# A change to a kernel

A Trainium2 kernel in raw Bass. Each change is traced through the code before it is run; then its result is given, and at the end why.

## The inputs

From the reference program:

~~~python
kernel_name = 'mk_seq_preln_d1_jaxref_r8_bb622b'
_drawn_inputs = setup_inputs
def setup_inputs(seed: int=0):
    np.random.seed(seed)
    _w = jnp.asarray
    def _L0_attn_setup():
        import jax, jax.numpy as jnp
        import numpy as np
        B, S, D, H = (4, 256, 128, 16)
        HD = D // H
        LN_EPS = 1e-05
        KERN_EPS = 1e-06
        def kernel_func(q, k):
            scores = jnp.einsum('bhqd,bhkd->bhqk', q, k) / jnp.sqrt(jnp.asarray(HD, q.dtype))
            w = jax.nn.relu(scores)
            return w / (jnp.sum(w, axis=-1, keepdims=True) + KERN_EPS)
        key = jax.random.key(seed)
        k1, k2, k3 = jax.random.split(key, 3)
        scale = 1.0 / np.sqrt(D)
        return {'x': jax.random.normal(k1, (B, S, D), dtype=jnp.float32), 'w_qkv': jax.random.normal(k2, (D, 3 * D), dtype=jnp.float32) * scale, 'w_out': jax.random.normal(k3, (D, D), dtype=jnp.float32) * scale, 'b_out': jnp.zeros((D,), dtype=jnp.float32), 'gamma': jnp.ones((D,), dtype=jnp.float32), 'beta': jnp.zeros((D,), dtype=jnp.float32)}
    _L0_attn_in = _L0_attn_setup()
    def _L0_ffn_setup():
        import jax, jax.numpy as jnp
        import numpy as np
        INPUT_SIZE = 128
        OUTPUT_SIZE = 128
        key = jax.random.key(seed)
        kx, kt, kp, ktn, kpn = jax.random.split(key, 5)
        x = jax.random.normal(kx, (8, 256, INPUT_SIZE), dtype=jnp.float32)
        theta = jax.random.normal(kt, (INPUT_SIZE, OUTPUT_SIZE), dtype=jnp.float32) * 0.02
        phi = jax.random.normal(kp, (INPUT_SIZE, OUTPUT_SIZE), dtype=jnp.float32) * 0.02
        theta_noise = jax.random.normal(ktn, (INPUT_SIZE, OUTPUT_SIZE), dtype=jnp.float32) * 0.01
        phi_noise = jax.random.normal(kpn, (INPUT_SIZE, OUTPUT_SIZE), dtype=jnp.float32) * 0.01
        return {'x': x, 'theta': theta, 'phi': phi, 'theta_noise': theta_noise, 'phi_noise': phi_noise}
    _L0_ffn_in = _L0_ffn_setup()
    _d = {'L0_attn_x': _L0_attn_in['x'], 'L0_attn_w_qkv': _L0_attn_in['w_qkv'], 'L0_attn_w_out': _L0_attn_in['w_out'], 'L0_attn_b_out': _L0_attn_in['b_out'], 'L0_attn_gamma': _L0_attn_in['gamma'], 'L0_attn_beta': _L0_attn_in['beta'], 'L0_ffn_theta': _L0_ffn_in['theta'], 'L0_ffn_phi': _L0_ffn_in['phi'], 'L0_ffn_theta_noise': _L0_ffn_in['theta_noise'], 'L0_ffn_phi_noise': _L0_ffn_in['phi_noise']}
    _x0 = _d['L0_attn_x']
    _d['L0_attn_x'] = jax.random.normal(jax.random.fold_in(jax.random.key(seed), 1), (1, 2048, 128), dtype=_x0.dtype)
    del _x0
    return _d
def setup_inputs(seed=0):
    import zlib
    import numpy as np
    out = dict(_drawn_inputs(seed))
    spreads = {'L0_attn_b_out': (0.0, 0.1), 'L0_attn_gamma': (1.0, 0.2), 'L0_attn_beta': (0.0, 0.1)}
    factors = {'L0_ffn_theta': 8.0, 'L0_ffn_theta_noise': 8.0}
    for name, (base, spread) in spreads.items():
        noise = np.random.default_rng([zlib.crc32(name.encode()), seed]).standard_normal(out[name].shape)
        drawn = base * np.exp(spread * noise) if base else spread * noise
        out[name] = jnp.asarray(drawn.astype(out[name].dtype))
    for name, factor in factors.items():
        out[name] = (out[name] * factor).astype(out[name].dtype)
    return out
~~~

## The kernel

This version passes the check below. Parts that the changes do not touch are left out, as marked.

~~~python
import math
from contextlib import ExitStack
import concourse.bass as bass
from concourse import mybir
F32 = mybir.dt.float32
F32R = mybir.dt.float32r
ALU = mybir.AluOpType
ACT = mybir.ActivationFunctionType
P = 128
S, D, H = 2048, 128, 16
HD = D // H
NT = S // P
TPC = 4
NC = NT // TPC
CW = TPC * P
G = 4
HPG = H // G
VW = 32
STEPS = G * NT
W_STEPS = 4
WARM_UP = 12
TAIL_WARM_UP = 20
PSUM_PAIRS = 3
LN_EPS = 1e-5
DEN_EPS = 1e-6 * math.sqrt(HD)
TWO_PI = 2 * math.pi
ROUND = 1.5 * 2.0**23
TWO_PI_PARTS = (6.28125, 0.0019340515136718750, TWO_PI - 6.28125 - 0.0019340515136718750)
PI_BELOW = 3.1415925
NORM_SEQ = 2
POST_SEQ = 7
class Own:
    def __init__(self, engine, sem, base=0):
        self.engine, self.sem, self.base, self.n = engine, sem, base, 0
# ... lines 35 to 37 left out
    def wait(self):
        self.engine.wait_ge(self.sem, self.base + self.n)
# ... lines 40 to 42 left out
def block_kernel(nc, x, w_qkv, w_out, b_out, gamma, beta, theta, phi, theta_noise, phi_noise, out):
    x_v = x.rearrange("o (p t) d -> p (o t) d", p=P)
    out_v = out.rearrange("o (p t) d -> p (o t) d", p=P)
    ctx = ExitStack()
    with ctx:
        def sb(name, shape, dt=F32):
            return ctx.enter_context(nc.sbuf_tensor(name, shape, dt))
        def sem(name):
            return ctx.enter_context(nc.semaphore(name))
        ident = sb("ident", [P, P])
        x_sb = sb("x_sb", [P, NT, D])
        xn = sb("xn", [P, NT, D])
        x_beta = sb("x_beta", [P, NT, D])
        xT = sb("xT", [P, NT * P])
        wqkv_sb = sb("wqkv_sb", [P, 3 * D])
        w3 = sb("w3", [P, 3, D])
        wout_sb = sb("wout_sb", [P, D])
        bout_b = sb("bout_b", [P, D])
        gamma_b = sb("gamma_b", [P, D])
        beta_b = sb("beta_b", [P, D])
        k_hi = sb("k_hi", [P, S], F32R)
        k_lo = sb("k_lo", [P, S], F32R)
        q_hi = sb("q_hi", [P, S], F32R)
        q_lo = sb("q_lo", [P, S], F32R)
        k_rep = sb("k_rep", [P, G, S], F32R)
        q_rep = sb("q_rep", [P, G, CW], F32R)
# ... lines 69 to 85 left out
        mv = sb("mv", [P, NT, 2])
        inv_var = sb("inv_var", [P, NT])
        rstd = sb("rstd", [P, NT])
# ... lines 89 to 93 left out
        rs_p = sb("rs_p", [P, TPC])
        sc = [ctx.enter_context(nc.psum_tensor(f"sc{i}", [P, 2, CW], F32)) for i in range(PSUM_PAIRS)]
        pv = [ctx.enter_context(nc.psum_tensor(f"pv{i}", [P, CW], F32)) for i in range(2)]
        xT_bank = [sc[0][:, 0, :], sc[0][:, 1, :], pv[1][:, :], pv[1][:, :]]
        k_bank = [sc[1][:, 0, :], sc[1][:, 1, :], pv[1][:, :], pv[1][:, :]]
        v_bank = [sc[2][:, 0, :], pv[0][:, :], pv[1][:, :], pv[1][:, :]]
        q_bank = [pv[0][:, :], pv[0][:, :], pv[1][:, :], pv[0][:, :]]
        x_loaded = [sem(f"x_loaded{c}") for c in range(NC)]
        wqkv_loaded = sem("wqkv_loaded")
        consts_loaded = sem("consts_loaded")
        angles_loaded = sem("angles_loaded")
        ident_zero = sem("ident_zero")
        ident_ready = sem("ident_ready")
        w3_ready = sem("w3_ready")
# ... lines 108 to 112 left out
        xn_ready = sem("xn_ready")
        xT_done = sem("xT_done")
        xT_ready = sem("xT_ready")
        k_done = sem("k_done")
        q_done = sem("q_done")
        v_done = sem("v_done")
        k_hi_ready = sem("k_hi_ready")
        k_lo_ready = sem("k_lo_ready")
        q_hi_ready = sem("q_hi_ready")
        q_lo_ready = sem("q_lo_ready")
        v_ready = sem("v_ready")
        k0_loaded = [sem(f"k0_loaded{c}") for c in range(NC)]
        k_loaded = [None] + [sem(f"k_loaded{g}") for g in range(1, G)]
        q_first = sem("q_first")
        q_loaded = [sem(f"q_loaded{g}") for g in range(G)]
        x_centred = sem("x_centred")
        xb_ready = sem("xb_ready")
        trig_own = sem("trig_own")
# ... lines 131 to 156 left out
        mag_ready = sem("mag_ready")
        x2_ready = sem("x2_ready")
        stored = sem("stored")
        def chunk(c):
            return bass.ds(c * TPC, TPC)
        class Part:
            def __init__(self, j, half=None):
                self.j, self.half = j, half
                self.n = j if half is None else j + half
# ... lines 166 to 174 left out
            def sl(self):
                return slice(self.lo, self.lo + self.tiles)
            def cols(self):
                return slice(self.lo * P, (self.lo + self.tiles) * P)
            def all(self):
                return range(self.lo, self.lo + self.tiles)
            def rows(self):
                return bass.ds(self.j * TPC + self.lo, self.tiles)
# ... lines 183 to 187 left out
        def row(v, d):
            return v[:, :].unsqueeze(1).to_broadcast([P, d, D])
        with nc.Block() as block:
            @block.sync
            def _(sp):
                def replicate_q(c, g):
                    for j in range(4):
                        src = q_lo if j % 2 else q_hi
                        sp.dma_start(
                            q_rep[j:P:4, g, :].bitcast(F32),
                            src[32 * g:32 * g + 32, bass.ds(c * CW, CW)].bitcast(F32),
                        ).then_inc(q_loaded[g], 16)
                def replicate_k(g, lo, n, done, parts=range(4)):
                    for j in parts:
                        src = k_lo if j // 2 else k_hi
                        sp.dma_start(
                            k_rep[j:P:4, g, lo:lo + n].bitcast(F32),
                            src[32 * g:32 * g + 32, lo:lo + n].bitcast(F32),
                        ).then_inc(done, 16)
                def store(part):
                    sp.wait_ge(x2_ready, part.n + 1 if part.half is None else part.j + 2 * part.half + 2)
                    sp.dma_start(out_v[:, part.rows(), :], x2[:, part.sl(), :]).then_inc(stored, 16)
                def next_queries(c, g):
                    if isinstance(c, int):
                        sp.wait_ge(q_lo_ready, c + 2)
                    for s in scores:
                        sp.wait_ge(s, STEPS * c + NT * (g + 1))
                    replicate_q(c + 1, g)
                sp.dma_start(x_sb[:, 0:TPC, :], x_v[:, 0:TPC, :]).then_inc(x_loaded[0], 16)
                sp.dma_start(wqkv_sb[:, :], w_qkv).then_inc(wqkv_loaded, 16)
                for c in range(1, NC):
                    sp.dma_start(x_sb[:, chunk(c), :], x_v[:, chunk(c), :]).then_inc(x_loaded[c], 16)
                for dst, src in ((bout_b, b_out), (gamma_b, gamma), (beta_b, beta)):
                    sp.dma_start(dst[:, :], src.partition_broadcast(P)).then_inc(consts_loaded, 16)
                sp.dma_start(wout_sb[:, :], w_out).then_inc(consts_loaded, 16)
                for n, src in enumerate((theta, phi, theta_noise, phi_noise)):
                    sp.dma_start(angles[:, n, :], src).then_inc(angles_loaded, 16)
                for c in range(NC):
                    sp.wait_ge(k_hi_ready, c + 1)
                    replicate_k(0, c * CW, CW, k0_loaded[c], (0, 1))
                    sp.wait_ge(k_lo_ready, c + 1)
                    replicate_k(0, c * CW, CW, k0_loaded[c], (2, 3))
                    if c == 0:
                        sp.wait_ge(q_lo_ready, 1)
                        for j in (1, 3):
                            sp.dma_start(q_rep[j:P:4, 0, :].bitcast(F32),
                                         q_lo[0:32, 0:CW].bitcast(F32)).then_inc(q_loaded[0], 16)
                for g in range(1, G):
                    replicate_q(0, g)
                    replicate_k(g, 0, S, k_loaded[g])
# ... lines 238 to 250 left out
            def _(pool):
                nc.gpsimd.memset(ident[:, :], 0.0).then_inc(ident_zero, 1)
                pool.wait_ge(ident_zero, 1)
                nc.gpsimd.affine_select(out=ident[:, :], in_=ident[:, :], compare_op=ALU.not_equal, fill=1.0,
                                        base=0, pattern=[[-1, P]], channel_multiplier=1).then_inc(ident_ready, 1)
                pool.wait_ge(wqkv_loaded, 16)
                for n in range(3):
                    src = wqkv_sb[:, :].rearrange("p (h c d) -> p c h d", h=H, c=3)[:, n]
                    nc.gpsimd.tensor_copy(w3[:, n, :].rearrange("p (h d) -> p h d", h=H), src).then_inc(w3_ready, 1)
                def pad_v(g):
                    heads = slice(HPG * g, HPG * (g + 1))
                    nc.gpsimd.memset(v_sb[:, :, heads, HD + 1:VW], 0.0).then_inc(v_pad, 1)
                    nc.gpsimd.memset(v_sb[:, :, heads, HD:HD + 1], 1.0).then_inc(v_pad, 1)
                def means(c):
                    return mv[:, chunk(c), 0:1].to_broadcast([P, TPC, D])
                def normalise_x(c):
                    pool.wait_ge(rstd_ready, c + 1)
                    nc.gpsimd.tensor_tensor(xn[:, chunk(c), :], x_sb[:, chunk(c), :],
                                            means(c), ALU.subtract).then_inc(centred, 1)
                    pool.wait_ge(centred, c)
                    nc.gpsimd.tensor_tensor(xn[:, chunk(c), :], xn[:, chunk(c), :],
                                            rstd[:, chunk(c)].unsqueeze(2).to_broadcast([P, TPC, D]),
                                            ALU.mult).then_inc(xn_ready, 1)
                pad_v(0)
                normalise_x(1)
                pool.wait_ge(q_hi_ready, 1)
                for j in (0, 2):
                    pool.dma_start(q_rep[j:P:4, 0, :].bitcast(F32), q_hi[0:32, 0:CW].bitcast(F32)).then_inc(q_first, 16)
                normalise_x(2)
                normalise_x(3)
                for g in range(1, G):
                    pad_v(g)
                nc.gpsimd.memset(averager[:, :], 1 / D).then_inc(averager_ready, 1)
                for c in range(NC):
                    nc.gpsimd.tensor_tensor(x_beta[:, chunk(c), :], x_sb[:, chunk(c), :], means(c),
                                            ALU.subtract).then_inc(x_centred, 1)
                pool.wait_ge(consts_loaded, 64)
                pool.wait_ge(xn_ready, NC)
                pool.wait_ge(xT_done, NC)
                for c in range(NC):
                    nc.gpsimd.tensor_tensor(xn[:, chunk(c), :], xn[:, chunk(c), :], row(bout_b, TPC),
                                            ALU.add).then_inc(xb_ready, 1)
                    pool.wait_ge(x_centred, c + 1)
                    nc.gpsimd.tensor_tensor(x_beta[:, chunk(c), :], x_beta[:, chunk(c), :], row(beta_b, TPC),
                                            ALU.add).then_inc(xb_ready, 1)
                def mean_again(part):
                    pool.wait_ge(x1_ready, part.n + 1)
# ... lines 298 to 320 left out
            def _(act):
                def root(c):
                    act.wait_ge(var_ready, c + 1)
                    nc.scalar.activation(rstd[:, chunk(c)], inv_var[:, chunk(c)], ACT.Sqrt).then_inc(rstd_ready, 1)
                def take_xT(c):
                    act.wait_ge(xT_done, c + 1)
                    nc.scalar.copy(xT[:, c * CW:(c + 1) * CW], xT_bank[c]).then_inc(xT_ready, 1)
                def take_k(c):
                    act.wait_ge(k_done, c + 1)
                    nc.scalar.copy(k_hi[:, c * CW:(c + 1) * CW], k_bank[c]).then_inc(k_hi_ready, 1)
                def take_q(c):
                    act.wait_ge(q_done, c + 1)
                    nc.scalar.copy(q_hi[:, c * CW:(c + 1) * CW], q_bank[c]).then_inc(q_hi_ready, 1)
                def take_v(c):
                    act.wait_ge(v_done, c + 1)
                    nc.scalar.copy(v_sb[:, chunk(c), :, 0:HD],
                                   v_bank[c].rearrange("p (t h d) -> p t h d", t=TPC, h=H)).then_inc(v_ready, 1)
                root(0)
                take_xT(0)
                root(1)
                take_k(0)
                take_q(0)
                root(2)
                take_xT(1)
                take_v(0)
                take_k(1)
                root(3)
                def relu_step(c, s):
                    act.wait_ge(scores[0], STEPS * c + s + 1)
                    nc.scalar.activation(w_buf[:, s % W_STEPS, 0:2, :], sc[2 * s % PSUM_PAIRS][:, :, :],
                                         ACT.Relu).then_inc(relu[0], 1)
                def take_pv(m, bank):
                    act.wait_ge(pv_done, m + 1)
                    if not isinstance(m, int) or m > 0:
                        act.wait_ge(pvT_done, m)
# ... lines 356 to 389 left out
                def run_pass(c, hooks):
                    for g in range(G):
                        for k in range(NT):
                            relu_step(c, NT * g + k)
                            if k == 1 and not (isinstance(c, int) and c == 0 and g == 0):
                                take_pv(G * c + g - 1, pv[(g + 1) % 2])
                            for at, hook in hooks:
                                if at == (g, k):
                                    hook()
                run_pass(0, [((0, 0), lambda: take_v(1)), ((0, 0), lambda: take_xT(2)), ((0, 2), lambda: take_xT(3)),
                             ((0, 4), lambda: take_k(2)), ((0, 6), lambda: take_k(3)),
                             ((0, 8), lambda: take_v(2)), ((0, 10), lambda: take_v(3)),
                             ((1, 8), lambda: take_q(1)), ((2, 8), lambda: take_q(2)),
                             ((3, 8), lambda: take_q(3)), ((2, 12), trig), ((3, 3), sqrt_table)])
# ... lines 404 to 417 left out
            @block.vector
            def _(dve):
                own = Own(dve, ln_own)
                def statistics(c):
                    dve.wait_ge(x_loaded[c], 16)
                    for t in range(c * TPC, (c + 1) * TPC):
                        last = nc.vector.bn_stats(stats[:, t, :], x_sb[:, t, :])
                    own(last)
                    for t in range(c * TPC, (c + 1) * TPC):
                        last = nc.vector.bn_aggr(mv[:, t, :], stats[:, t, :])
                    own(last)
                    own(nc.vector.tensor_scalar_add(inv_var[:, chunk(c)], mv[:, chunk(c), 1], LN_EPS))
                    nc.vector.reciprocal(inv_var[:, chunk(c)], inv_var[:, chunk(c)]).then_inc(var_ready, 1)
                def normalise_x(c):
                    dve.wait_ge(rstd_ready, c + 1)
                    for t in range(c * TPC, (c + 1) * TPC):
                        last = nc.vector.tensor_scalar(xn[:, t, :], x_sb[:, t, :], mv[:, t, 0:1], rstd[:, t:t + 1],
                                                       ALU.subtract, ALU.mult)
                    last.then_inc(xn_ready, 1)
                def low_part(lo, hi, hi_ready, lo_ready, c, bank):
                    cols = slice(c * CW, (c + 1) * CW)
                    dve.wait_ge(hi_ready, c + 1)
                    nc.vector.tensor_tensor(lo[:, cols], bank, hi[:, cols].bitcast(F32),
                                            ALU.subtract).then_inc(lo_ready, 1)
                def take_k(c):
                    low_part(k_lo, k_hi, k_hi_ready, k_lo_ready, c, k_bank[c])
                def take_q(c):
                    low_part(q_lo, q_hi, q_hi_ready, q_lo_ready, c, q_bank[c])
                statistics(0)
                normalise_x(0)
                statistics(1)
                statistics(2)
                take_k(0)
                take_q(0)
                statistics(3)
                take_k(1)
                def relu_step(c, s):
                    dve.wait_ge(scores[1], STEPS * c + s + 1)
                    nc.vector.tensor_scalar(w_buf[:, s % W_STEPS, 2:4, :], sc[(2 * s + 1) % PSUM_PAIRS][:, :, :],
                                            0.0, None, ALU.max).then_inc(relu[1], 1)
                def normalise(m, bank, g, tiles=slice(0, TPC), c=None):
                    own = Own(dve, norm_own, NORM_SEQ * m)
                    n = tiles.stop - tiles.start
# ... lines 461 to 470 left out
                def trig_angles(own):
                    both = angles[:, 0:2, :]
                    def add_noise():
                        dve.wait_ge(angles_loaded, 64)
                        own(nc.vector.tensor_tensor(both, both, angles[:, 2:4, :], ALU.add))
                    def in_turns():
                        nc.vector.tensor_scalar(turns[:, 0, :], angles[:, 0, :], 1 / TWO_PI, 0.25, ALU.mult, ALU.add)
                        own(nc.vector.tensor_scalar(turns[:, 1, :], angles[:, 1, :], 1 / TWO_PI, None, ALU.mult))
                    def whole_turns():
                        own(nc.vector.tensor_scalar_add(turns[:, :, :], turns[:, :, :], ROUND))
                        own(nc.vector.tensor_scalar_add(turns[:, :, :], turns[:, :, :], -ROUND))
                    def subtract(part):
                        own(nc.vector.scalar_tensor_tensor(out=both, in0=turns[:, :, :], scalar=-part, in1=both,
                                                           op0=ALU.mult, op1=ALU.add))
                    def clamp():
                        own(nc.vector.tensor_scalar_add(angles[:, 0, :], angles[:, 0, :], math.pi / 2))
                        nc.vector.tensor_scalar(both, both, PI_BELOW, -PI_BELOW, ALU.min,
                                                ALU.max).then_inc(angles_ready, 1)
                    return [add_noise, in_turns, whole_turns,
                            *(lambda part=part: subtract(part) for part in TWO_PI_PARTS), clamp]
# ... lines 491 to 538 left out
                def run_pass(c, hooks):
                    for g in range(G):
                        for k in range(NT):
                            relu_step(c, NT * g + k)
                            if k == 3 and not (isinstance(c, int) and c == 0 and g == 0):
                                normalise(G * c + g - 1, pv[(g + 1) % 2], (g - 1) % G, c=c)
                            for at, hook in hooks:
                                if at == (g, k):
                                    hook()
                own = Own(dve, trig_own)
                run_pass(0, [((0, 4), lambda: take_k(2)), ((0, 6), lambda: take_k(3)),
                             ((1, 8), lambda: take_q(1)), ((2, 8), lambda: take_q(2)),
                             ((3, 8), lambda: take_q(3)), ((3, 13), centre_ffn_w)]
                         + [((1 + n // 8, 9 + n % 8 if n < 7 else n - 7), part)
                            for n, part in enumerate(trig_angles(own))])
                dve.wait_ge(xb_ready, 2 * NC)
                dve.wait_ge(consts_loaded, 64)
                with dve.Fori(1, NC) as c:
                    run_pass(c, after_pass(c - 1))
# ... lines 558 to 579 left out
                        stage(part, 1)
            @block.tensor
            def _(pe):
                def transpose_x(c):
                    pe.wait_ge(xn_ready, c + 1)
                    if c == 3:
                        pe.wait_ge(xT_ready, 3)
                    for t in range(TPC):
                        last = nc.tensor.transpose(xT_bank[c][:, t * P:(t + 1) * P], xn[:, c * TPC + t, :],
                                                   ident[:, :])
                    last.then_inc(xT_done, 1)
                def project_k(c):
                    if c == 2:
                        pe.wait_ge(xT_ready, 4)
                    elif c == 3:
                        pe.wait_ge(k_hi_ready, 3)
                        pe.wait_ge(k_lo_ready, 3)
                    else:
                        pe.wait_ge(xT_ready, c + 1)
                    nc.tensor.matmul(k_bank[c], w3[:, 1, :], xT[:, c * CW:(c + 1) * CW], start=True,
                                     stop=True).then_inc(k_done, 1)
                def project_q(c):
                    if c > 0:
                        pe.wait_ge(normed, c)
                    nc.tensor.matmul(q_bank[c], w3[:, 0, :], xT[:, c * CW:(c + 1) * CW], start=True,
                                     stop=True).then_inc(q_done, 1)
                def project_v(c):
                    if c == 2:
                        pe.wait_ge(k_hi_ready, 4)
                        pe.wait_ge(k_lo_ready, 4)
                    elif c == 3:
                        pe.wait_ge(v_ready, 3)
                    for t in range(TPC):
                        last = nc.tensor.matmul(v_bank[c][:, t * P:(t + 1) * P],
                                                xT[:, (c * TPC + t) * P:(c * TPC + t + 1) * P], w3[:, 2, :],
                                                start=True, stop=True)
                    last.then_inc(v_done, 1)
                def warm_up(n):
                    for _ in range(n):
                        nc.tensor.matmul(pv[0][:, 0:P], ident[:, :], ident[:, :], start=True, stop=True)
                pe.wait_ge(ident_ready, 1)
                warm_up(WARM_UP)
                transpose_x(0)
                pe.wait_ge(w3_ready, 3)
                project_k(0)
                project_q(0)
                project_v(0)
                transpose_x(1)
                project_k(1)
                pe.wait_ge(q_lo_ready, 1)
                warm_up(WARM_UP // 2)
                def score_step(c, s):
                    g, k = divmod(s, NT)
                    first = isinstance(c, int) and c == 0
                    if k == 0:
                        if first and g == 0:
                            pe.wait_ge(q_first, 32)
                            pe.wait_ge(q_loaded[0], 32)
                        else:
                            pe.wait_ge(q_loaded[g], 64 * (c + 1) - (32 if g == 0 else 0))
                    if first and g == 0 and k % TPC == 0:
                        pe.wait_ge(k0_loaded[k // TPC], 64)
                    if first and g > 0 and k == 0:
                        pe.wait_ge(k_loaded[g], 64)
                    for half in range(2):
# ... lines 645 to 652 left out
                        elif buf == 0:
                            pe.wait_ge(xT_ready, 2)
                        elif buf == 1:
                            pe.wait_ge(k_hi_ready, 2)
                            pe.wait_ge(k_lo_ready, 2)
                        else:
                            pe.wait_ge(v_ready, 1)
                        for i in (2 * half, 2 * half + 1):
                            rows = slice(32 * i, 32 * i + 32)
# ... lines 662 to 664 left out
                def value_step(c, s):
                    g, k = divmod(s, NT)
                    first = isinstance(c, int) and c == 0
                    bank = pv[g % 2]
                    if k == 0:
                        if first:
                            pe.wait_ge(v_pad, 2 * (g + 1))
                        if not first or g >= 2:
                            pe.wait_ge(normed, G * c + g - 1)
                        if first and g == 1:
                            pe.wait_ge(v_ready, NC)
                        if first and g >= 2:
                            pe.wait_ge(q_lo_ready, g)
                        if not first and g == 0:
                            pe.wait_ge(q_lo_ready, NC)
                        if not first and g == 1:
                            pe.wait_ge(y_ready, c)
                        if not first and g == 2:
                            pe.wait_ge(sq_ready, 2 * c)
                    if first and g == 0 and k % TPC == 0:
                        pe.wait_ge(v_ready, max(2, k // TPC + 1))
                    for i in (1, 2, 3, 0):
                        if i in (1, 2):
                            pe.wait_ge(relu[i // 2], STEPS * c + s + 1)
                        last = nc.tensor.matmul(bank[32 * i:32 * i + 32, :], v_sb[:, k, HPG * g + i, :],
                                                w_buf[:, s % W_STEPS, i, :], start=(k == 0), stop=(k == NT - 1))
                    if k == NT - 1:
                        last.then_inc(pv_done, 1)
# ... lines 693 to 735 left out
                def run_pass(c, hooks):
                    for s in range(STEPS):
                        score_step(c, s)
                        if s == 0:
                            if isinstance(c, int) and c == 0:
                                project_v(1)
                                transpose_x(2)
                            else:
                                value_step(c - 1, STEPS - 1)
                            continue
                        g, k = divmod(s - 1, NT)
                        if k == 2 and not (isinstance(c, int) and c == 0 and g == 0):
                            transpose_pv(G * c + g - 1, pv[(g + 1) % 2])
                        for at, hook in hooks:
                            if at == (g, k):
                                hook()
                        value_step(c, s - 1)
                run_pass(0, [((0, 1), lambda: transpose_x(3)), ((0, 3), lambda: project_k(2)),
                             ((0, 5), lambda: project_k(3)), ((0, 7), lambda: project_v(2)),
                             ((0, 9), lambda: project_v(3))]
                         + [((c, 7), lambda c=c: project_q(c)) for c in range(1, NC)] + [((3, 11), ffn_means)])
                pe.wait_ge(consts_loaded, 64)
# ... lines 758 to 773 left out
_INS = ["x", "w_qkv", "w_out", "b_out", "gamma", "beta", "theta", "phi", "theta_noise", "phi_noise"]
def kernel(**inputs):
# ... lines 776 to 780 left out
    for name in _INS:
# ... lines 782 to 784 left out
        args.append(nc.dram_tensor(f"{name}_dram", a.shape, mybir.dt.from_np(a.dtype), kind="ExternalInput").ap())
    args.append(nc.dram_tensor("out_dram", (1, S, D), F32, kind="ExternalOutput").ap())
# ... lines 787 to 790 left out
~~~

## The check

Each version is built for the chip and then run in the instruction-level simulator with its race detector on. The run must end, and the outputs must be finite and agree with the reference within bounds. A version can fail by a data race, a semaphore race, a deadlock, NaN or inf, wrong values, a read of memory that it has not written, or a refusal by the build. The simulator fills memory that was never written with NaN and refuses most reads of bytes that still belong to an earlier tile.

## Change 1, to the kernel above

~~~diff
--- before.py
+++ after.py
@@ -56,6 +56,10 @@
         xT = sb("xT", [P, NT * P])
         wqkv_sb = sb("wqkv_sb", [P, 3 * D])
         w3 = sb("w3", [P, 3, D])
+        w_rep = sb("w_rep", [P, 2, P])
+        k_head = sb("k_head", [P, CW], F32R)
+        q_head = sb("q_head", [P, CW], F32R)
+        low_rows = sb("low_rows", [P, 2])
         wout_sb = sb("wout_sb", [P, D])
         bout_b = sb("bout_b", [P, D])
         gamma_b = sb("gamma_b", [P, D])
@@ -94,11 +98,19 @@
         rs_p = sb("rs_p", [P, TPC])
         sc = [ctx.enter_context(nc.psum_tensor(f"sc{i}", [P, 2, CW], F32)) for i in range(PSUM_PAIRS)]
         pv = [ctx.enter_context(nc.psum_tensor(f"pv{i}", [P, CW], F32)) for i in range(2)]
-        xT_bank = [sc[0][:, 0, :], sc[0][:, 1, :], pv[1][:, :], pv[1][:, :]]
-        k_bank = [sc[1][:, 0, :], sc[1][:, 1, :], pv[1][:, :], pv[1][:, :]]
-        v_bank = [sc[2][:, 0, :], pv[0][:, :], pv[1][:, :], pv[1][:, :]]
-        q_bank = [pv[0][:, :], pv[0][:, :], pv[1][:, :], pv[0][:, :]]
+        xT_bank = [sc[0][:, 0, :], pv[1][:, :], pv[1][:, :], pv[1][:, :]]
+        k_bank = [pv[1][:, :], pv[0][:, :], pv[1][:, :], pv[1][:, :]]
+        v_bank = [sc[2][:, 0, :], pv[1][:, :], pv[1][:, :], pv[1][:, :]]
+        q_bank = [pv[1][:, :], pv[0][:, :], pv[1][:, :], pv[0][:, :]]
         x_loaded = [sem(f"x_loaded{c}") for c in range(NC)]
+        x_second = sem("x_second")
+        w_rep_ready = sem("w_rep_ready")
+        rows_own = sem("rows_own")
+        xn_tile = sem("xn_tile")
+        rep_done = sem("rep_done")
+        k_head_ready = sem("k_head_ready")
+        q_head_ready = sem("q_head_ready")
+        rep_ready = sem("rep_ready")
         wqkv_loaded = sem("wqkv_loaded")
         consts_loaded = sem("consts_loaded")
         angles_loaded = sem("angles_loaded")
@@ -121,9 +133,8 @@
         q_hi_ready = sem("q_hi_ready")
         q_lo_ready = sem("q_lo_ready")
         v_ready = sem("v_ready")
-        k0_loaded = [sem(f"k0_loaded{c}") for c in range(NC)]
+        k0_loaded = [None] + [sem(f"k0_loaded{c}") for c in range(1, NC)]
         k_loaded = [None] + [sem(f"k_loaded{g}") for g in range(1, G)]
-        q_first = sem("q_first")
         q_loaded = [sem(f"q_loaded{g}") for g in range(G)]
         x_centred = sem("x_centred")
         xb_ready = sem("xb_ready")
@@ -157,6 +168,8 @@
         mag_ready = sem("mag_ready")
         x2_ready = sem("x2_ready")
         stored = sem("stored")
+        def k_turn(c):
+            return (4, 1, 2, 3)[c]
         def chunk(c):
             return bass.ds(c * TPC, TPC)
         class Part:
@@ -213,7 +226,7 @@
                     for s in scores:
                         sp.wait_ge(s, STEPS * c + NT * (g + 1))
                     replicate_q(c + 1, g)
-                sp.dma_start(x_sb[:, 0:TPC, :], x_v[:, 0:TPC, :]).then_inc(x_loaded[0], 16)
+                sp.dma_start(x_sb[:, 0:2, :], x_v[:, 0:2, :]).then_inc(x_loaded[0], 16)
                 sp.dma_start(wqkv_sb[:, :], w_qkv).then_inc(wqkv_loaded, 16)
                 for c in range(1, NC):
                     sp.dma_start(x_sb[:, chunk(c), :], x_v[:, chunk(c), :]).then_inc(x_loaded[c], 16)
@@ -222,16 +235,15 @@
                 sp.dma_start(wout_sb[:, :], w_out).then_inc(consts_loaded, 16)
                 for n, src in enumerate((theta, phi, theta_noise, phi_noise)):
                     sp.dma_start(angles[:, n, :], src).then_inc(angles_loaded, 16)
-                for c in range(NC):
-                    sp.wait_ge(k_hi_ready, c + 1)
+                for c in range(1, NC):
+                    sp.wait_ge(k_hi_ready, k_turn(c))
                     replicate_k(0, c * CW, CW, k0_loaded[c], (0, 1))
-                    sp.wait_ge(k_lo_ready, c + 1)
+                    sp.wait_ge(k_lo_ready, k_turn(c))
                     replicate_k(0, c * CW, CW, k0_loaded[c], (2, 3))
-                    if c == 0:
-                        sp.wait_ge(q_lo_ready, 1)
-                        for j in (1, 3):
-                            sp.dma_start(q_rep[j:P:4, 0, :].bitcast(F32),
-                                         q_lo[0:32, 0:CW].bitcast(F32)).then_inc(q_loaded[0], 16)
+                sp.wait_ge(k_hi_ready, NC)
+                sp.wait_ge(k_lo_ready, NC)
+                sp.wait_ge(q_hi_ready, 1)
+                sp.wait_ge(q_lo_ready, 1)
                 for g in range(1, G):
                     replicate_q(0, g)
                     replicate_k(g, 0, S, k_loaded[g])
@@ -253,14 +265,19 @@
                 pool.wait_ge(ident_zero, 1)
                 nc.gpsimd.affine_select(out=ident[:, :], in_=ident[:, :], compare_op=ALU.not_equal, fill=1.0,
                                         base=0, pattern=[[-1, P]], channel_multiplier=1).then_inc(ident_ready, 1)
-                pool.wait_ge(wqkv_loaded, 16)
-                for n in range(3):
-                    src = wqkv_sb[:, :].rearrange("p (h c d) -> p c h d", h=H, c=3)[:, n]
-                    nc.gpsimd.tensor_copy(w3[:, n, :].rearrange("p (h d) -> p h d", h=H), src).then_inc(w3_ready, 1)
                 def pad_v(g):
                     heads = slice(HPG * g, HPG * (g + 1))
                     nc.gpsimd.memset(v_sb[:, :, heads, HD + 1:VW], 0.0).then_inc(v_pad, 1)
                     nc.gpsimd.memset(v_sb[:, :, heads, HD:HD + 1], 1.0).then_inc(v_pad, 1)
+                pad_v(0)
+                pool.wait_ge(wqkv_loaded, 16)
+                for n in (1, 0):
+                    src = wqkv_sb[:, :].rearrange("p (h c d) -> p c h d", h=H, c=3)[:, n, 0:HPG]
+                    nc.gpsimd.tensor_copy(w_rep[:, n, :].rearrange("p (h d j) -> p h d j", h=HPG, j=4),
+                                          src.unsqueeze(3).to_broadcast([P, HPG, HD, 4])).then_inc(w_rep_ready, 1)
+                for n in range(3):
+                    src = wqkv_sb[:, :].rearrange("p (h c d) -> p c h d", h=H, c=3)[:, n]
+                    nc.gpsimd.tensor_copy(w3[:, n, :].rearrange("p (h d) -> p h d", h=H), src).then_inc(w3_ready, 1)
                 def means(c):
                     return mv[:, chunk(c), 0:1].to_broadcast([P, TPC, D])
                 def normalise_x(c):
@@ -271,22 +288,20 @@
                     nc.gpsimd.tensor_tensor(xn[:, chunk(c), :], xn[:, chunk(c), :],
                                             rstd[:, chunk(c)].unsqueeze(2).to_broadcast([P, TPC, D]),
                                             ALU.mult).then_inc(xn_ready, 1)
-                pad_v(0)
                 normalise_x(1)
-                pool.wait_ge(q_hi_ready, 1)
-                for j in (0, 2):
-                    pool.dma_start(q_rep[j:P:4, 0, :].bitcast(F32), q_hi[0:32, 0:CW].bitcast(F32)).then_inc(q_first, 16)
                 normalise_x(2)
+                pad_v(1)
                 normalise_x(3)
-                for g in range(1, G):
+                for g in range(2, G):
                     pad_v(g)
                 nc.gpsimd.memset(averager[:, :], 1 / D).then_inc(averager_ready, 1)
                 for c in range(NC):
                     nc.gpsimd.tensor_tensor(x_beta[:, chunk(c), :], x_sb[:, chunk(c), :], means(c),
                                             ALU.subtract).then_inc(x_centred, 1)
                 pool.wait_ge(consts_loaded, 64)
-                pool.wait_ge(xn_ready, NC)
-                pool.wait_ge(xT_done, NC)
+                pool.wait_ge(xn_ready, NC - 1)
+                pool.wait_ge(xn_tile, TPC)
+                pool.wait_ge(xT_done, NC + 1)
                 for c in range(NC):
                     nc.gpsimd.tensor_tensor(xn[:, chunk(c), :], xn[:, chunk(c), :], row(bout_b, TPC),
                                             ALU.add).then_inc(xb_ready, 1)
@@ -323,10 +338,10 @@
                     act.wait_ge(var_ready, c + 1)
                     nc.scalar.activation(rstd[:, chunk(c)], inv_var[:, chunk(c)], ACT.Sqrt).then_inc(rstd_ready, 1)
                 def take_xT(c):
-                    act.wait_ge(xT_done, c + 1)
+                    act.wait_ge(xT_done, c + 2)
                     nc.scalar.copy(xT[:, c * CW:(c + 1) * CW], xT_bank[c]).then_inc(xT_ready, 1)
                 def take_k(c):
-                    act.wait_ge(k_done, c + 1)
+                    act.wait_ge(k_done, k_turn(c))
                     nc.scalar.copy(k_hi[:, c * CW:(c + 1) * CW], k_bank[c]).then_inc(k_hi_ready, 1)
                 def take_q(c):
                     act.wait_ge(q_done, c + 1)
@@ -335,16 +350,21 @@
                     act.wait_ge(v_done, c + 1)
                     nc.scalar.copy(v_sb[:, chunk(c), :, 0:HD],
                                    v_bank[c].rearrange("p (t h d) -> p t h d", t=TPC, h=H)).then_inc(v_ready, 1)
+                def take_head(head, bank, n, ready):
+                    act.wait_ge(rep_done, n + 1)
+                    nc.scalar.copy(head[:, :], bank).then_inc(ready, 1)
+                act.dma_start(x_sb[:, 2:TPC, :], x_v[:, 2:TPC, :]).then_inc(x_second, 16)
                 root(0)
-                take_xT(0)
+                for half in range(2):
+                    act.wait_ge(xT_done, half + 1)
+                    cols = slice(half * 2 * P, (half + 1) * 2 * P)
+                    nc.scalar.copy(xT[:, cols], xT_bank[0][:, cols]).then_inc(xT_ready, 1)
                 root(1)
-                take_k(0)
-                take_q(0)
+                take_head(k_head, sc[1][:, 0, :], 0, k_head_ready)
                 root(2)
+                take_head(q_head, pv[0][:, :], 1, q_head_ready)
+                take_v(0)
                 take_xT(1)
-                take_v(0)
-                take_k(1)
-                root(3)
                 def relu_step(c, s):
                     act.wait_ge(scores[0], STEPS * c + s + 1)
                     nc.scalar.activation(w_buf[:, s % W_STEPS, 0:2, :], sc[2 * s % PSUM_PAIRS][:, :, :],
@@ -396,8 +416,9 @@
                             for at, hook in hooks:
                                 if at == (g, k):
                                     hook()
-                run_pass(0, [((0, 0), lambda: take_v(1)), ((0, 0), lambda: take_xT(2)), ((0, 2), lambda: take_xT(3)),
-                             ((0, 4), lambda: take_k(2)), ((0, 6), lambda: take_k(3)),
+                run_pass(0, [((0, 0), lambda: take_k(1)), ((0, 1), lambda: take_xT(2)), ((0, 2), lambda: root(3)),
+                             ((0, 2), lambda: take_v(1)), ((0, 3), lambda: take_k(2)), ((0, 4), lambda: take_xT(3)),
+                             ((0, 5), lambda: take_k(3)), ((0, 6), lambda: take_k(0)), ((0, 7), lambda: take_q(0)),
                              ((0, 8), lambda: take_v(2)), ((0, 10), lambda: take_v(3)),
                              ((1, 8), lambda: take_q(1)), ((2, 8), lambda: take_q(2)),
                              ((3, 8), lambda: take_q(3)), ((2, 12), trig), ((3, 3), sqrt_table)])
@@ -418,9 +439,18 @@
             @block.vector
             def _(dve):
                 own = Own(dve, ln_own)
+                rows = Own(dve, rows_own)
+                dve.wait_ge(ident_ready, 1)
+                nc.vector.tensor_reduce(low_rows[:, 0:1], ident[:, :].rearrange("p (a j) -> p a j", j=2)[:, :, 1],
+                                        mybir.AxisListType.X, ALU.add)
+                rows(nc.vector.tensor_reduce(low_rows[:, 1:2], ident[:, :].rearrange("p (a j) -> p a j", j=4)[:, :, 2:4],
+                                             mybir.AxisListType.XY, ALU.add))
+                rows(nc.vector.tensor_scalar_mul(low_rows[:, :], low_rows[:, :], -1.0))
                 def statistics(c):
                     dve.wait_ge(x_loaded[c], 16)
                     for t in range(c * TPC, (c + 1) * TPC):
+                        if t == 2:
+                            dve.wait_ge(x_second, 16)
                         last = nc.vector.bn_stats(stats[:, t, :], x_sb[:, t, :])
                     own(last)
                     for t in range(c * TPC, (c + 1) * TPC):
@@ -431,26 +461,27 @@
                 def normalise_x(c):
                     dve.wait_ge(rstd_ready, c + 1)
                     for t in range(c * TPC, (c + 1) * TPC):
-                        last = nc.vector.tensor_scalar(xn[:, t, :], x_sb[:, t, :], mv[:, t, 0:1], rstd[:, t:t + 1],
-                                                       ALU.subtract, ALU.mult)
-                    last.then_inc(xn_ready, 1)
-                def low_part(lo, hi, hi_ready, lo_ready, c, bank):
+                        nc.vector.tensor_scalar(xn[:, t, :], x_sb[:, t, :], mv[:, t, 0:1], rstd[:, t:t + 1],
+                                                ALU.subtract, ALU.mult).then_inc(xn_tile, 1)
+                def low_part(lo, hi, hi_ready, lo_ready, c, bank, turn):
                     cols = slice(c * CW, (c + 1) * CW)
-                    dve.wait_ge(hi_ready, c + 1)
+                    dve.wait_ge(hi_ready, turn)
                     nc.vector.tensor_tensor(lo[:, cols], bank, hi[:, cols].bitcast(F32),
                                             ALU.subtract).then_inc(lo_ready, 1)
                 def take_k(c):
-                    low_part(k_lo, k_hi, k_hi_ready, k_lo_ready, c, k_bank[c])
+                    low_part(k_lo, k_hi, k_hi_ready, k_lo_ready, c, k_bank[c], k_turn(c))
                 def take_q(c):
-                    low_part(q_lo, q_hi, q_hi_ready, q_lo_ready, c, q_bank[c])
+                    low_part(q_lo, q_hi, q_hi_ready, q_lo_ready, c, q_bank[c], c + 1)
+                def low_rows_of(out, head, bank, n, ready):
+                    dve.wait_ge(ready, 1)
+                    nc.vector.scalar_tensor_tensor(out=out, in0=head[:, :].bitcast(F32), scalar=low_rows[:, n:n + 1],
+                                                   in1=bank, op0=ALU.mult, op1=ALU.add).then_inc(rep_ready, 1)
                 statistics(0)
                 normalise_x(0)
                 statistics(1)
                 statistics(2)
-                take_k(0)
-                take_q(0)
-                statistics(3)
-                take_k(1)
+                low_rows_of(k_rep[:, 0, 0:CW], k_head, sc[1][:, 0, :], 1, k_head_ready)
+                low_rows_of(q_rep[:, 0, :], q_head, pv[0][:, :], 0, q_head_ready)
                 def relu_step(c, s):
                     dve.wait_ge(scores[1], STEPS * c + s + 1)
                     nc.vector.tensor_scalar(w_buf[:, s % W_STEPS, 2:4, :], sc[(2 * s + 1) % PSUM_PAIRS][:, :, :],
@@ -545,12 +576,14 @@
                             for at, hook in hooks:
                                 if at == (g, k):
                                     hook()
-                own = Own(dve, trig_own)
-                run_pass(0, [((0, 4), lambda: take_k(2)), ((0, 6), lambda: take_k(3)),
+                trig = Own(dve, trig_own)
+                run_pass(0, [((0, 0), lambda: take_k(1)), ((0, 1), lambda: statistics(3)),
+                             ((0, 3), lambda: take_k(2)), ((0, 5), lambda: take_k(3)),
+                             ((0, 6), lambda: take_k(0)), ((0, 7), lambda: take_q(0)),
                              ((1, 8), lambda: take_q(1)), ((2, 8), lambda: take_q(2)),
                              ((3, 8), lambda: take_q(3)), ((3, 13), centre_ffn_w)]
                          + [((1 + n // 8, 9 + n % 8 if n < 7 else n - 7), part)
-                            for n, part in enumerate(trig_angles(own))])
+                            for n, part in enumerate(trig_angles(trig))])
                 dve.wait_ge(xb_ready, 2 * NC)
                 dve.wait_ge(consts_loaded, 64)
                 with dve.Fori(1, NC) as c:
@@ -580,33 +613,50 @@
                         stage(part, 1)
             @block.tensor
             def _(pe):
+                def transpose_first():
+                    for t in range(TPC):
+                        pe.wait_ge(xn_tile, t + 1)
+                        last = nc.tensor.transpose(xT_bank[0][:, t * P:(t + 1) * P], xn[:, t, :], ident[:, :])
+                        if t % 2:
+                            last.then_inc(xT_done, 1)
+                def project_rep(n, bank):
+                    pe.wait_ge(w_rep_ready, 2 - n)
+                    nc.tensor.matmul(bank, w_rep[:, n, :], xT[:, 0:CW], start=True,
+                                     stop=True).then_inc(rep_done, 1)
                 def transpose_x(c):
-                    pe.wait_ge(xn_ready, c + 1)
-                    if c == 3:
+                    pe.wait_ge(xn_ready, c)
+                    if c == 2:
                         pe.wait_ge(xT_ready, 3)
+                    elif c == 3:
+                        pe.wait_ge(k_hi_ready, k_turn(2))
+                        pe.wait_ge(k_lo_ready, k_turn(2))
                     for t in range(TPC):
                         last = nc.tensor.transpose(xT_bank[c][:, t * P:(t + 1) * P], xn[:, c * TPC + t, :],
                                                    ident[:, :])
                     last.then_inc(xT_done, 1)
                 def project_k(c):
+                    pe.wait_ge(xT_ready, c + 2)
                     if c == 2:
-                        pe.wait_ge(xT_ready, 4)
-                    elif c == 3:
-                        pe.wait_ge(k_hi_ready, 3)
-                        pe.wait_ge(k_lo_ready, 3)
-                    else:
-                        pe.wait_ge(xT_ready, c + 1)
+                        pe.wait_ge(v_ready, 2)
+                    elif c == 0:
+                        pe.wait_ge(k_hi_ready, k_turn(3))
+                        pe.wait_ge(k_lo_ready, k_turn(3))
                     nc.tensor.matmul(k_bank[c], w3[:, 1, :], xT[:, c * CW:(c + 1) * CW], start=True,
                                      stop=True).then_inc(k_done, 1)
                 def project_q(c):
                     if c > 0:
                         pe.wait_ge(normed, c)
+                    else:
+                        pe.wait_ge(k_hi_ready, NC)
+                        pe.wait_ge(k_lo_ready, NC)
                     nc.tensor.matmul(q_bank[c], w3[:, 0, :], xT[:, c * CW:(c + 1) * CW], start=True,
                                      stop=True).then_inc(q_done, 1)
                 def project_v(c):
-                    if c == 2:
-                        pe.wait_ge(k_hi_ready, 4)
-                        pe.wait_ge(k_lo_ready, 4)
+                    if c == 1:
+                        pe.wait_ge(xT_ready, 4)
+                    elif c == 2:
+                        pe.wait_ge(q_hi_ready, 1)
+                        pe.wait_ge(q_lo_ready, 1)
                     elif c == 3:
                         pe.wait_ge(v_ready, 3)
                     for t in range(TPC):
@@ -619,25 +669,22 @@
                         nc.tensor.matmul(pv[0][:, 0:P], ident[:, :], ident[:, :], start=True, stop=True)
                 pe.wait_ge(ident_ready, 1)
                 warm_up(WARM_UP)
-                transpose_x(0)
+                transpose_first()
+                pe.wait_ge(xT_ready, 2)
+                project_rep(1, sc[1][:, 0, :])
+                project_rep(0, pv[0][:, :])
                 pe.wait_ge(w3_ready, 3)
-                project_k(0)
-                project_q(0)
                 project_v(0)
                 transpose_x(1)
-                project_k(1)
-                pe.wait_ge(q_lo_ready, 1)
-                warm_up(WARM_UP // 2)
                 def score_step(c, s):
                     g, k = divmod(s, NT)
                     first = isinstance(c, int) and c == 0
                     if k == 0:
                         if first and g == 0:
-                            pe.wait_ge(q_first, 32)
-                            pe.wait_ge(q_loaded[0], 32)
+                            pe.wait_ge(rep_ready, 2)
                         else:
-                            pe.wait_ge(q_loaded[g], 64 * (c + 1) - (32 if g == 0 else 0))
-                    if first and g == 0 and k % TPC == 0:
+                            pe.wait_ge(q_loaded[g], 64 * (c + 1) - (64 if g == 0 else 0))
+                    if first and g == 0 and k % TPC == 0 and k > 0:
                         pe.wait_ge(k0_loaded[k // TPC], 64)
                     if first and g > 0 and k == 0:
                         pe.wait_ge(k_loaded[g], 64)
@@ -653,8 +700,7 @@
                         elif buf == 0:
                             pe.wait_ge(xT_ready, 2)
                         elif buf == 1:
-                            pe.wait_ge(k_hi_ready, 2)
-                            pe.wait_ge(k_lo_ready, 2)
+                            pe.wait_ge(rep_ready, 1)
                         else:
                             pe.wait_ge(v_ready, 1)
                         for i in (2 * half, 2 * half + 1):
@@ -681,8 +727,11 @@
                             pe.wait_ge(y_ready, c)
                         if not first and g == 2:
                             pe.wait_ge(sq_ready, 2 * c)
+                    if first and g == 0 and k == 0:
+                        pe.wait_ge(k_hi_ready, k_turn(1))
+                        pe.wait_ge(k_lo_ready, k_turn(1))
                     if first and g == 0 and k % TPC == 0:
-                        pe.wait_ge(v_ready, max(2, k // TPC + 1))
+                        pe.wait_ge(v_ready, k // TPC + 1)
                     for i in (1, 2, 3, 0):
                         if i in (1, 2):
                             pe.wait_ge(relu[i // 2], STEPS * c + s + 1)
@@ -738,8 +787,7 @@
                         score_step(c, s)
                         if s == 0:
                             if isinstance(c, int) and c == 0:
-                                project_v(1)
-                                transpose_x(2)
+                                project_k(1)
                             else:
                                 value_step(c - 1, STEPS - 1)
                             continue
@@ -750,8 +798,10 @@
                             if at == (g, k):
                                 hook()
                         value_step(c, s - 1)
-                run_pass(0, [((0, 1), lambda: transpose_x(3)), ((0, 3), lambda: project_k(2)),
-                             ((0, 5), lambda: project_k(3)), ((0, 7), lambda: project_v(2)),
+                run_pass(0, [((0, 0), lambda: transpose_x(2)), ((0, 1), lambda: project_v(1)),
+                             ((0, 2), lambda: project_k(2)), ((0, 3), lambda: transpose_x(3)),
+                             ((0, 4), lambda: project_k(3)), ((0, 5), lambda: project_k(0)),
+                             ((0, 6), lambda: project_q(0)), ((0, 7), lambda: project_v(2)),
                              ((0, 9), lambda: project_v(3))]
                          + [((c, 7), lambda c=c: project_q(c)) for c in range(1, NC)] + [((3, 11), ffn_means)])
                 pe.wait_ge(consts_loaded, 64)
~~~

### Trace

1. Hunks in order.
 - New SBUF: `w_rep`, `k_head`, `q_head`, `low_rows`.
 - The bank tables move: `xT_bank[0]` = `sc[0][:, 0, :]`, most others `pv[1]`; `k_bank[1]` = `pv[0]`.
 - New semaphores; `q_first` and `k0_loaded[0]` go. `k_turn` = (4,1,2,3).
 - SP: x chunk 0 is split (tiles 0-1 here, 2-3 on ACT under `x_second`); group 0's K replication covers chunks 1-3 only.
 - Pool: `pad_v` moves, `w_rep` copies are added, the q DMA goes, the xn waits change.
 - ACT: halved `take_xT(0)`, `take_head`, new hook order.
 - DVE: `low_rows`, per-tile `xn_tile`, `low_rows_of`, new hooks, `own` renamed `trig`.
 - PE: `transpose_first`, `project_rep`, new waits and hooks.

2. Is the layout of the replicated projection right? `w_rep` columns are (h d j), so output partition is 32h+4d+j. The DMA form wrote `k_rep[j:P:4]` from row r=8h+d, thus partition 4r+j: the same. K had `j // 2` choose lo, so rows j=2,3. `low_rows[:, 1:2]` sums ident over `2:4`, is 1 there, then -1. Q had `j % 2`; column 0 sums odd rows. The calls pass n=1 for K and n=0 for Q. Low rows give bank minus head; the others give the bank, rounded by the F32R output. The values agree.

3. Who writes these bytes before use? `w_rep_ready` goes 1 (K), 2 (Q); `project_rep` waits 2-n, so 1 then 2. `rep_done` 1 and 2 gate `take_head`. `low_rows` is produced by two reduces, only the second counted; `statistics` uses the same last-instruction count on this FIFO engine. The body of `Own.__call__` is left out, so the wait inside it is not visible. `scalar_tensor_tensor` has one PSUM tensor input, the permitted number. The 4-D pool copy has shape [128,4,8,4] on both sides.

4. Does the split load leave a reader early? `statistics(0)` waits `x_loaded[0]` 16, then at t=2 `x_second` 16. Pool's later `x_sb` reads follow `rstd_ready`, which follows `var_ready`, which follows that wait. Closed through that chain.

5. Counters of `xT`. `xT_done`: 1, 2 (halves), 3, 4, 5; `take_xT(c)` waits c+2: 3, 4, 5. `xT_ready`: 2 after the halves, then 3, 4, 5. `project_k(c)` waits c+2: for 1, 3; for 3, 5; for 0, 2. Pool waits `xT_done` 5 and `xn_tile` 4. These match.

6. `pv[1]` ownership, run by hand. `transpose_x(1)` writes it; ACT empties it (`xT_ready` 3). `transpose_x(2)` waits 3. `project_v(1)` waits `xT_ready` 4. `project_k(2)` waits `v_ready` 2. `transpose_x(3)` waits k_hi and k_lo at 2. `project_k(3)` waits `xT_ready` 5. `project_k(0)` waits 3 on both k counters, `project_q(0)` 4 on both, `project_v(2)` `q_hi_ready`/`q_lo_ready` 1, `project_v(3)` `v_ready` 3; group 1's `value_step` waits `v_ready` 4. Every handover has its reader.

7. `pv[0]`: the warm-up and Q head come first; `score_step(0,0)` waits `rep_ready` 2 before `project_k(1)`. `value_step(0,0)` waits both K counters at 1. Scores' first uses: `sc[0]` waits `xT_ready` 2, `sc[1]` `rep_ready` 1, `sc[2]` `v_ready` 1. These close on the visible branches; the rest of `score_step` is left out.

8. Can the new hooks deadlock? After `score_step(0,0)`, PE reaches `project_k(1)`, whose `xT_ready` 3 ACT supplied before its pass. At s=1 `transpose_x(2)` needs `xn_ready` 2, from `root(2)`. At s=4 `transpose_x(3)` needs `xn_ready` 3, from `root(3)` after ACT's step 2, fed by DVE `statistics(3)` after step 1. At s=4 also `k0_loaded[1]` needs only K turn 1. At s=8 `k0_loaded[2]` needs turn 2, at s=12 turn 3. `take_v(2)` follows step 8, before `value_step` 8 at s=9. No cycle is visible.

9. Query counting: no initial DMA fills `q_loaded[0]`, so pass c waits 64·(c+1)-64: 64 for c=1, 192 for c=3. For other groups 64·(c+1) stands. SP overwrites `q_rep` group 0 only after `scores` reach 16, and those matmuls followed `rep_ready`. Renaming `own` to `trig` keeps `statistics(3)` on `ln_own`, whose count continues. `centre_ffn_w` is left out.

10. The halved transposes. PE: `pe.wait_ge(xn_tile, t + 1)`, then a transpose to `xT_bank[0][:, t * P:(t + 1) * P]`, with `if t % 2: last.then_inc(xT_done, 1)`. ACT: `act.wait_ge(xT_done, half + 1)` then `nc.scalar.copy(xT[:, cols], xT_bank[0][:, cols])`. By hand: t=0 writes columns 0-127, t=1 128-255, count 1. ACT may now read 0-255. PE goes on to t=2, columns 256-383, gated only by `xn_tile` 3, then t=3.

11. Do those overlap in memory? The bytes are disjoint: 0-1023 read, 1024-2047 written per partition. The bank is not: `sc[0][:, 0, :]` is 512 fp32, exactly one 2 KiB bank, all 128 partitions on both sides. Is there an order between the t=2 transpose and ACT's first copy? PE waits for `xT_ready` 2 only after `transpose_first`, in front of `project_rep`; DVE's third `xn_tile` does not depend on ACT's copy. So nothing orders them. The Trainium skill's PSUM page states that a TensorE write with a ScalarE read in one bank and quadrant collides even at disjoint columns, and must be guarded by bank rather than address.

12. Is overlap in time plausible? DVE normalises tile 2 directly after tile 1, while ACT starts its 256-column copy after transpose 1. The skill gives ScalarE a fixed cost of about 190 ns plus 0.83 ns per element, so the copy lasts some 400 ns, long enough for tile 2's normalisation and transpose to fall inside. The earlier form incremented `xT_done` once, after all four transposes.

13. Weighing. Layout, counts, bank handovers and hooks close. The unordered pair of step 11 remains: PE writing columns 256-511 of `sc[0]` bank 0 while ACT reads columns 0-255 of it. It falls at the very start of the run, before any result. The doubt is whether the detector judges by bank or only by bytes; the rule of the chip is by bank. The forecast is a PSUM bank conflict, with a pass as the alternative if only bytes are compared.

Verdict before the run: it fails with a data race (chance of passing: 36 in 100).

### Result

The version failed with a data race.

~~~text
PsumBankConflict: PSUM bank conflict (core 0): Activation READ(sc0) and the earlier PE WRITE(sc0) both use PSUM bank 0, partitions 0-31, and nothing orders them: the earlier instruction is PE instruction #16 and engine Activation is only synchronized with PE instructions through #14.
Prior Instruction I-1661 :  PE Matmult wait:S[xn_tile]>=4 out=[dt.float32@sc0_set+384:[[1024, 128], [1, 128]]] in=[dt.float32@ident_set:[[128, 128], [1, 128]], dt.float32@xn_set+384:[[2048, 128], [1, 128]]] start_tensor_calc=True stop_tensor_calc=True is_transpose=True tile_size=(128, 128) tile_position=(0, 0)  update:S[xT_done]++1
Current Instruction I-342 : ACT TensorCopy wait:S[xT_done]>=1 out=[dt.float32@xT_set:[[2048, 128], [1, 256]]] in=[dt.float32@sc0_set:[[1024, 128], [1, 256]]]  update:S[xT_ready]++1
~~~

## Trying a fix

Step 11 found this. PE #16 is I-1661, the t=3 transpose into `sc0`; Activation's I-342 is the first half copy, synchronized only through #14, the t=1 transpose, by `xT_done` 1. The repair puts the second half in the free bank `sc[0][:, 1, :]`, keeping the overlap.

~~~diff
--- before.py
+++ after.py
@@ -359,5 +359,5 @@
                     act.wait_ge(xT_done, half + 1)
                     cols = slice(half * 2 * P, (half + 1) * 2 * P)
-                    nc.scalar.copy(xT[:, cols], xT_bank[0][:, cols]).then_inc(xT_ready, 1)
+                    nc.scalar.copy(xT[:, cols], sc[0][:, half, 0:2 * P]).then_inc(xT_ready, 1)
                 root(1)
                 take_head(k_head, sc[1][:, 0, :], 0, k_head_ready)
@@ -617,5 +617,6 @@
                     for t in range(TPC):
                         pe.wait_ge(xn_tile, t + 1)
-                        last = nc.tensor.transpose(xT_bank[0][:, t * P:(t + 1) * P], xn[:, t, :], ident[:, :])
+                        last = nc.tensor.transpose(sc[0][:, t // 2, t % 2 * P:(t % 2 + 1) * P], xn[:, t, :],
+                                                   ident[:, :])
                         if t % 2:
                             last.then_inc(xT_done, 1)
~~~

Tiles 0-1 now use bank 0 and tiles 2-3 use bank 1 of `sc[0]`; each copy waits for its own bank's two transposes. The first scores still wait for `xT_ready` 2, which frees both banks. No count or space total changes. The main risk is a later fault that the early stop hid, perhaps on left-out score or feed-forward lines; the printed handovers close, so a pass is likely. Chance of passing: 83 in 100.

The patched version passed the check.

The run confirms that the two-bank form passes the simulator's check; it was not run on a chip. The patch cures the fault: t=2 and t=3 write a bank that the first copy does not read. No wait is added and the early copy stays. It gives up only the use of `xT_bank[0]` and keeps bank 1 of `sc[0]` busy until the second copy.

## Why change 1 failed

The Trainium skill's PSUM page gives the rule: TensorE writing while ScalarE reads one bank and quadrant collides even at disjoint columns, with an error and mostly wrong data for the reader. A chip would be harmed whenever the two overlap in time; not run there. Before the change, the single `xT_done` increment after all four transposes protected these lines.

The trace in hindsight. The forecast was right. Steps 10 and 11 decided it, and they hold. Step 12 argued from the t=2 transpose where the message names the t=3 one; both are unordered against the first copy.

The result settles the doubt in step 13: the detector compares banks, not only bytes. The patched version passed, so the check found no second fault behind this one.

Steps 3, 7 and 9 rested partly on left-out lines (`Own.__call__`, part of `score_step`, `centre_ffn_w`) and said so.

To carry over. When a PSUM hand-over is split so that the reader starts on a finished part, check that the part still being written lies in another bank (or quadrant), not just in other columns.
